# Final combine phase re-tiled from batch pairs to four independently pipelined token tiles, with output stores issued from the scalar queue

A Trainium2 kernel in raw Bass, reviewed for correctness before it was run.

## The reference

~~~python
import numpy as np
import jax
import jax.numpy as jnp
def _softmax(x, axis=-1):
    return jax.nn.softmax(x, axis=axis)
def _gelu(x):
    return jax.nn.gelu(x, approximate=True)
def _silu(x):
    return jax.nn.silu(x)
def _sigmoid(x):
    return jax.nn.sigmoid(x)
def _layernorm(x, axis=-1, eps=1e-05):
    m = jnp.mean(x, axis=axis, keepdims=True)
    v = jnp.var(x, axis=axis, keepdims=True)
    return (x - m) / jnp.sqrt(v + eps)
def _scatter_add(tgt, idx, src, axis=0):
    return tgt.at[idx].add(src)
def _segment_sum(src, seg, n):
    return jax.ops.segment_sum(src, seg, n)
kernel_name = 'mk_adaln_d1_jaxref_r8_2598e1'
def setup_inputs(seed: int=0):
    np.random.seed(seed)
    _w = jnp.asarray
    def _L0_attn_setup():
        import jax, jax.numpy as jnp
        import numpy as np
        B, L, DIM = (2, 512, 256)
        HEAD_DIM = 128
        H = DIM // HEAD_DIM
        CHUNK = 64
        NS_STEPS = 2
        BASE_LR_INV = float(np.log(np.expm1(0.01)))
        def silu(x):
            return x * jax.nn.sigmoid(x)
        def silu_backprop(dy, x):
            s = jax.nn.sigmoid(x)
            return dy * s * (1.0 + x * (1.0 - s))
        def newtonschulz5(G, steps=NS_STEPS):
            a, b, c = (3.4445, -4.775, 2.0315)
            X = G.astype(jnp.bfloat16)
            X = X / (jnp.linalg.norm(X, axis=(1, 2), keepdims=True) + 1e-07)
            for _ in range(steps):
                A = X @ X.transpose(0, 2, 1)
                Bm = b * A + c * (A @ A)
                X = a * X + Bm @ X
            return X
        key = jax.random.key(seed)
        ks = jax.random.split(key, 8)
        gain = np.sqrt(2.0)
        x = jax.random.normal(ks[0], (B, L, DIM), jnp.float32)
        w0 = jax.random.normal(ks[1], (H, HEAD_DIM, HEAD_DIM), jnp.float32) * (gain / np.sqrt(HEAD_DIM))
        w1 = jax.random.normal(ks[2], (H, HEAD_DIM, HEAD_DIM), jnp.float32) * (gain / np.sqrt(HEAD_DIM))
        w2 = jax.random.normal(ks[3], (H, HEAD_DIM, HEAD_DIM), jnp.float32) * (gain / np.sqrt(HEAD_DIM))
        W_qkv = jax.random.normal(ks[4], (DIM, 3 * DIM), jnp.float32) / np.sqrt(DIM)
        W_lr = jax.random.normal(ks[5], (DIM, 3 * H), jnp.float32) / np.sqrt(DIM)
        b_lr = jnp.zeros((3 * H,), jnp.float32)
        W_proj = jax.random.normal(ks[6], (DIM, DIM), jnp.float32) / np.sqrt(DIM)
        onorm_w = jnp.ones((HEAD_DIM,), jnp.float32)
        return {'x': x, 'w0': w0, 'w1': w1, 'w2': w2, 'W_qkv': W_qkv, 'W_lr': W_lr, 'b_lr': b_lr, 'W_proj': W_proj, 'onorm_w': onorm_w}
    _L0_attn_in = _L0_attn_setup()
    def _L0_ffn_setup():
        import jax, jax.numpy as jnp
        import numpy as np
        TOP_K = 6
        CAP_FACTOR = 2
        def _shared_swiglu(x, wg, wu, wd):
            return jax.nn.silu(x @ wg.T) * (x @ wu.T) @ wd.T
        key = jax.random.key(seed)
        ks = jax.random.split(key, 8)
        B, S, D, E, F, FS = (4, 256, 256, 64, 176, 352)
        scale = jnp.float32(0.02)
        return {'hidden_states': jax.random.normal(ks[0], (B, S, D), jnp.float32), 'gate_w': jax.random.normal(ks[1], (E, D), jnp.float32) * scale, 'w_gate': jax.random.normal(ks[2], (E, F, D), jnp.float32) * scale, 'w_up': jax.random.normal(ks[3], (E, F, D), jnp.float32) * scale, 'w_down': jax.random.normal(ks[4], (E, D, F), jnp.float32) * scale, 'sh_gate': jax.random.normal(ks[5], (FS, D), jnp.float32) * scale, 'sh_up': jax.random.normal(ks[6], (FS, D), jnp.float32) * scale, 'sh_down': jax.random.normal(ks[7], (D, FS), jnp.float32) * scale}
    _L0_ffn_in = _L0_ffn_setup()
    _L0_c = _w((lambda *s: np.random.randn(*s).astype(np.float32) * 0.05)(16, 256))
    _L0_wmod = _w((lambda *s: np.random.randn(*s).astype(np.float32) * 0.05)(256, 6 * 256) * 256 ** (-0.5))
    _d = {'L0_attn_x': _L0_attn_in['x'], 'L0_attn_w0': _L0_attn_in['w0'], 'L0_attn_w1': _L0_attn_in['w1'], 'L0_attn_w2': _L0_attn_in['w2'], 'L0_attn_W_qkv': _L0_attn_in['W_qkv'], 'L0_attn_W_lr': _L0_attn_in['W_lr'], 'L0_attn_b_lr': _L0_attn_in['b_lr'], 'L0_attn_W_proj': _L0_attn_in['W_proj'], 'L0_attn_onorm_w': _L0_attn_in['onorm_w'], 'L0_ffn_gate_w': _L0_ffn_in['gate_w'], 'L0_ffn_w_gate': _L0_ffn_in['w_gate'], 'L0_ffn_w_up': _L0_ffn_in['w_up'], 'L0_ffn_w_down': _L0_ffn_in['w_down'], 'L0_ffn_sh_gate': _L0_ffn_in['sh_gate'], 'L0_ffn_sh_up': _L0_ffn_in['sh_up'], 'L0_ffn_sh_down': _L0_ffn_in['sh_down'], 'L0_c': _L0_c, 'L0_wmod': _L0_wmod}
    _x0 = _d['L0_attn_x']
    _d['L0_attn_x'] = jax.random.normal(jax.random.fold_in(jax.random.key(seed), 1), (16, 256, 256), dtype=_x0.dtype)
    del _x0
    return _d
def reference(L0_attn_x, L0_attn_w0, L0_attn_w1, L0_attn_w2, L0_attn_W_qkv, L0_attn_W_lr, L0_attn_b_lr, L0_attn_W_proj, L0_attn_onorm_w, L0_ffn_gate_w, L0_ffn_w_gate, L0_ffn_w_up, L0_ffn_w_down, L0_ffn_sh_gate, L0_ffn_sh_up, L0_ffn_sh_down, L0_c, L0_wmod):
    def _L0_attn_ref(x, w0, w1, w2, W_qkv, W_lr, b_lr, W_proj, onorm_w):
        import jax, jax.numpy as jnp
        import numpy as np
        B, L, DIM = (2, 512, 256)
        HEAD_DIM = 128
        H = DIM // HEAD_DIM
        CHUNK = 64
        NS_STEPS = 2
        BASE_LR_INV = float(np.log(np.expm1(0.01)))
        def silu(x):
            return x * jax.nn.sigmoid(x)
        def silu_backprop(dy, x):
            s = jax.nn.sigmoid(x)
            return dy * s * (1.0 + x * (1.0 - s))
        def newtonschulz5(G, steps=NS_STEPS):
            a, b, c = (3.4445, -4.775, 2.0315)
            X = G.astype(jnp.bfloat16)
            X = X / (jnp.linalg.norm(X, axis=(1, 2), keepdims=True) + 1e-07)
            for _ in range(steps):
                A = X @ X.transpose(0, 2, 1)
                Bm = b * A + c * (A @ A)
                X = a * X + Bm @ X
            return X
        b, l, d = x.shape
        bh = b * H
        qkv = silu(x @ W_qkv)
        qkv = qkv.reshape(b, l, 3, H, HEAD_DIM).transpose(2, 0, 3, 1, 4).reshape(3, bh, l, HEAD_DIM)
        q, k, v = (qkv[0], qkv[1], qkv[2])
        q = q / (jnp.linalg.norm(q, axis=2, keepdims=True) + 1e-05)
        k = k / (jnp.linalg.norm(k, axis=2, keepdims=True) + 1e-05)
        lr = jax.nn.softplus(x @ W_lr + b_lr + BASE_LR_INV)
        lr = lr.reshape(b, l, 3, H, 1).transpose(2, 0, 3, 1, 4).reshape(3, bh, l, 1)
        lr0, lr1, lr2 = (lr[0], lr[1], lr[2])
        w0b = jnp.tile(w0, (b, 1, 1))
        w1b = jnp.tile(w1, (b, 1, 1))
        w2b = jnp.tile(w2, (b, 1, 1))
        w0n = jnp.linalg.norm(jax.lax.stop_gradient(w0b), axis=1, keepdims=True)
        w1n = jnp.linalg.norm(jax.lax.stop_gradient(w1b), axis=1, keepdims=True)
        w2n = jnp.linalg.norm(jax.lax.stop_gradient(w2b), axis=1, keepdims=True)
        nC = l // CHUNK
        def resh(t):
            return t.reshape(bh, nC, CHUNK, t.shape[-1]).transpose(1, 0, 2, 3)
        qc, kc, vc, l0c, l1c, l2c = map(resh, (q, k, v, lr0, lr1, lr2))
        def step(carry, inp):
            w0_, w1_, w2_ = carry
            qi, ki, vi, lr0i, lr1i, lr2i = inp
            gate = ki @ w0_
            hb = ki @ w2_
            sg = silu(gate)
            hidden = sg * hb
            dhidden = vi @ w1_.transpose(0, 2, 1)
            dhbm = dhidden * sg
            dgate = dhidden * hb
            dgba = silu_backprop(dgate, gate)
            w1g = newtonschulz5(jnp.einsum('bch,bcd->bhd', hidden * lr1i, vi))
            w0g = newtonschulz5(jnp.einsum('bcd,bch->bdh', ki * lr0i, dgba))
            w2g = newtonschulz5(jnp.einsum('bcd,bch->bdh', ki * lr2i, dhbm))
            w1_ = w1_ + w1g
            w0_ = w0_ + w0g
            w2_ = w2_ + w2g
            w0_ = w0_ / (jnp.linalg.norm(w0_, axis=1, keepdims=True) + 1e-05) * w0n
            w1_ = w1_ / (jnp.linalg.norm(w1_, axis=1, keepdims=True) + 1e-05) * w1n
            w2_ = w2_ / (jnp.linalg.norm(w2_, axis=1, keepdims=True) + 1e-05) * w2n
            oi = silu(qi @ w0_) * (qi @ w2_) @ w1_
            return ((w0_, w1_, w2_), oi)
        (_, _, _), out = jax.lax.scan(step, (w0b, w1b, w2b), (qc, kc, vc, l0c, l1c, l2c))
        out = out.transpose(1, 0, 2, 3).reshape(bh, l, HEAD_DIM)
        out = out * jax.lax.rsqrt(jnp.mean(out * out, axis=-1, keepdims=True) + 1e-05) * onorm_w
        out = out.reshape(b, H, l, HEAD_DIM).transpose(0, 2, 1, 3).reshape(b, l, d)
        return out @ W_proj
    def _L0_ffn_ref(hidden_states, gate_w, w_gate, w_up, w_down, sh_gate, sh_up, sh_down):
        import jax, jax.numpy as jnp
        import numpy as np
        TOP_K = 6
        CAP_FACTOR = 2
        def _shared_swiglu(x, wg, wu, wd):
            return jax.nn.silu(x @ wg.T) * (x @ wu.T) @ wd.T
        B, S, D = hidden_states.shape
        E = gate_w.shape[0]
        x = hidden_states.reshape(-1, D)
        N = x.shape[0]
        A = N * TOP_K
        C = CAP_FACTOR * ((A + E - 1) // E)
        scores = jax.nn.softmax(x @ gate_w.T, axis=-1)
        topk_w, topk_idx = jax.lax.top_k(scores, TOP_K)
        topk_w = topk_w / (topk_w.sum(-1, keepdims=True) + 1e-20)
        flat_e = topk_idx.reshape(-1)
        flat_w = topk_w.reshape(-1)
        order = jnp.argsort(flat_e)
        se = flat_e[order]
        st = order // TOP_K
        sw = flat_w[order]
        counts = jnp.bincount(flat_e, length=E)
        offsets = jnp.cumsum(counts) - counts
        pos = jnp.arange(A) - offsets[se]
        valid = pos < C
        pos_c = jnp.minimum(pos, C - 1)
        buf = jnp.zeros((E, C, D), x.dtype).at[se, pos_c].add(jnp.where(valid[:, None], x[st], jnp.zeros((), x.dtype)))
        g = jnp.einsum('ecd,efd->ecf', buf, w_gate)
        u = jnp.einsum('ecd,efd->ecf', buf, w_up)
        eo = jnp.einsum('ecf,edf->ecd', jax.nn.silu(g) * u, w_down)
        gathered = eo[se, pos_c] * (sw * valid.astype(sw.dtype))[:, None]
        y = jnp.zeros_like(x).at[st].add(gathered).reshape(B, S, D)
        return y + _shared_swiglu(hidden_states, sh_gate, sh_up, sh_down)
    x = L0_attn_x
    mod = (_silu(L0_c) @ L0_wmod).reshape(L0_c.shape[0], 6, 1, -1)
    sa, ca, ga, sb, cb, gb = (mod[:, 0], mod[:, 1], mod[:, 2], mod[:, 3], mod[:, 4], mod[:, 5])
    ga = (2 * (ga >= 0) - 1) * jnp.maximum(jnp.abs(ga), 0.25)
    gb = (2 * (gb >= 0) - 1) * jnp.maximum(jnp.abs(gb), 0.25)
    h = _layernorm(x, axis=-1) * (1 + ca) + sa
    x = x + ga * _L0_attn_ref(h, L0_attn_w0, L0_attn_w1, L0_attn_w2, L0_attn_W_qkv, L0_attn_W_lr, L0_attn_b_lr, L0_attn_W_proj, L0_attn_onorm_w)
    h = _layernorm(x, axis=-1) * (1 + cb) + sb
    x = x + gb * _L0_ffn_ref(h, L0_ffn_gate_w, L0_ffn_w_gate, L0_ffn_w_up, L0_ffn_w_down, L0_ffn_sh_gate, L0_ffn_sh_up, L0_ffn_sh_down)
    return x
_drawn_inputs = setup_inputs
def setup_inputs(seed=0):
    import zlib
    import numpy as np
    out = dict(_drawn_inputs(seed))
    spreads = {'L0_attn_b_lr': (0.0, 0.8), 'L0_attn_onorm_w': (1.0, 0.2)}
    factors = {'L0_ffn_gate_w': 8.0,
     'L0_ffn_w_gate': 8.0,
     'L0_ffn_w_up': 8.0,
     'L0_ffn_w_down': 8.0,
     'L0_ffn_sh_gate': 8.0,
     'L0_ffn_sh_up': 8.0,
     'L0_ffn_sh_down': 8.0}
    for name, (base, spread) in spreads.items():
        noise = np.random.default_rng([zlib.crc32(name.encode()), seed]).standard_normal(out[name].shape)
        drawn = base * np.exp(spread * noise) if base else spread * noise
        out[name] = jnp.asarray(drawn.astype(out[name].dtype))
    for name, factor in factors.items():
        out[name] = (out[name] * factor).astype(out[name].dtype)
    return out
~~~

## The kernel before

This version passed the check below.

Parts that the change does not touch are left out, as marked.

~~~python
from contextlib import ExitStack
import numpy as np
import concourse.bass as bass
from concourse import mybir
F32 = mybir.dt.float32
BF16 = mybir.dt.bfloat16
I32 = mybir.dt.int32
ACT = mybir.ActivationFunctionType
ALU = mybir.AluOpType
AX_X = mybir.AxisListType.X
P = 128
B, L, D = 16, 256, 256
H, HD = 2, 128
KD = D // P
N = B * L
UPB = L // P
NLR = 3 * H
CH = 64
NC = L // CH
BG = 4
NG = B // BG
E, TOPK = 64, 6
F, FS = 176, 352
CAP = 2 * ((N * TOPK + E - 1) // E)
CT = CAP // P
TT = N // P
NT = -(-((N * TOPK + E * (P - 1)) // P) // P) * P
WRING = 8
TILES_AHEAD = 8
ACT_SET = "sigmoid_and_others"
BASE_LR_INV = float(np.log(np.expm1(0.01)))
NS_A, NS_B, NS_C = 3.4375, -4.78125, 2.03125
BIG = float(1 << 17)
class PhaseSems:
# ... lines 35 to 38 left out
    def take(self, name):
        self.taken.append(self.nc.alloc_semaphore(name))
# ... lines 41 to 45 left out
class Sig:
    def __init__(self, sems, name, per, step=1, ahead=False):
        self.sem = sems.take(name)
        self.per, self.step, self.off = per, step, per if ahead else 0
    def prefill(self, eng):
        eng.sem_inc(self.sem, self.off * self.step)
    def at(self, it, j):
# ... lines 53 to 73 left out
def phase_modulation(nc, T):
    with ExitStack() as ctx:
        sems = ctx.enter_context(PhaseSems(nc))
        def sb(name, shape, dt=F32):
            return ctx.enter_context(nc.sbuf_tensor("m_" + name, shape, dt))
# ... lines 79 to 86 left out
        psM = ctx.enter_context(nc.psum_tensor("psM", [P, 3, 512], F32))
# ... lines 88 to 91 left out
        def _(sp):
# ... lines 93 to 95 left out
            sp.wait_ge(dve_done, 12)
            sp.dma_start(T["mod"].rearrange("b j d -> b (j d)"), mod[:, :, :].rearrange("b j d -> b (j d)")).then_inc(stored, 16)
            sp.wait_ge(stored, 16)
        @block.scalar
# ... lines 100 to 133 left out
def phase_qkv(nc, T):
    STATS, NORMALISE, MODULATE, TURNH, QKV, SILU, NORM, TURNY = range(8)
    ORDER = ((STATS, 0), (QKV, 1), (NORM, 2), (NORMALISE, 0), (MODULATE, 0), (TURNY, 2), (SILU, 1), (TURNH, 0))
    with ExitStack() as ctx:
        sems = ctx.enter_context(PhaseSems(nc))
        def sb(name, shape, dt=F32):
            return ctx.enter_context(nc.sbuf_tensor("q_" + name, shape, dt))
        def ps(name, shape, dt=F32):
            return ctx.enter_context(nc.psum_tensor("q_" + name, shape, dt))
        def sig(name, per, step=1, ahead=False):
            return Sig(sems, "q_" + name, per, step, ahead)
        ident = sb("ident", [P, P])
# ... lines 146 to 202 left out
        def _(sp):
# ... lines 204 to 210 left out
            sp.dma_start(wlr[:, :, :], T["wlr"].rearrange("(k p) n -> p k n", p=P)).then_inc(wload, 16)
            sp.dma_start(blr[:, :], T["blr"].rearrange("(a n) -> a n", a=1).broadcast_to([P, NLR])).then_inc(wload, 16)
            y_free.prefill(sp)
            out_t.prefill(sp)
# ... lines 215 to 265 left out
        def _(pe):
# ... lines 267 to 278 left out
            def qkv(it):
                pe.wait_ge(hTd.sem, hTd.at(it, 1))
                for u in range(UPB):
                    pe.wait_ge(yd.sem, yd.before(it, u + 1))
                    pe.wait_ge(zd.sem, zd.before(it, u + 1))
                    for lo, hi in ((0, 512), (512, 768)):
# ... lines 285 to 289 left out
            def turn_y(it):
                for u in range(UPB):
                    pe.wait_ge(qkd.sem, qkd.at(it, u + 1))
                    pe.wait_ge(tTd.sem, tTd.before(it, 2) if u == 0 else tTd.at(it, 1))
                    for j in range(3 * H):
                        mm = pe.transpose(psT[:, j * P:(j + 1) * P], y[:, u, j * P:(j + 1) * P], ident[:, :])
# ... lines 296 to 298 left out
        def _(act):
# ... lines 300 to 307 left out
            def sigmoid(it):
                for u in range(UPB):
                    act.wait_ge(qps.sem, qps.at(it, u + 1))
                    act.wait_ge(yd.sem, yd.before(it, u + 1))
                    act.activation(ex[:, u, :], psQ[:, u, 0:768], ACT.Sigmoid).then_inc(exd.sem, 1)
            def square(it):
                for u in range(UPB):
                    act.wait_ge(yd.sem, yd.at(it, u + 1))
                    act.wait_ge(ssd.sem, ssd.before(it, u + 1))
                    act.activation(sq[:, u, :], y[:, u, 0:2 * D], ACT.Square).then_inc(sqd.sem, 1)
# ... lines 318 to 324 left out
        def _(v):
# ... lines 326 to 329 left out
            def token_stats(it):
# ... lines 331 to 337 left out
                v.wait_ge(ag.sem, ag.at(it, 2))
                v.tensor_scalar(rstd[:, :], aggr[:, :, 1], 1e-5, None, ALU.add).then_inc(lv.sem, 1)
            def normalise(it):
                v.wait_ge(rs.sem, rs.at(it, 1))
# ... lines 342 to 345 left out
            def silu(it):
                v.wait_ge(y_free.sem, y_free.before(it, 1))
                for u in range(UPB):
                    v.wait_ge(exd.sem, exd.at(it, u + 1))
                    v.scalar_tensor_tensor(out=zl[:, u, :], in0=psQ[:, u, 768:768 + NLR], scalar=BASE_LR_INV,
                                           in1=blr[:, :], op0=ALU.add, op1=ALU.add).then_inc(zd.sem, 1)
                    v.tensor_tensor(y[:, u, :], psQ[:, u, 0:768], ex[:, u, :], ALU.mult).then_inc(yd.sem, 1)
            def sum_squares(it):
                for u in range(UPB):
# ... lines 355 to 357 left out
            def norm_qk(it):
                v.wait_ge(nrd.sem, nrd.at(it, 1))
                v.tensor_scalar(nrm[:, :, :], nrm[:, :, :], 1e-5, None, ALU.add).then_inc(n1.sem, 1)
                v.wait_ge(n1.sem, n1.at(it, 1))
                v.reciprocal(nrm[:, :, :], nrm[:, :, :]).then_inc(n2.sem, 1)
# ... lines 363 to 369 left out
def phase_rates(nc, T):
    with ExitStack() as ctx:
        sems = ctx.enter_context(PhaseSems(nc))
        z, a, lr = (ctx.enter_context(nc.sbuf_tensor(n, [P, TT * NLR], F32)) for n in ("rz", "ra", "rl"))
# ... lines 374 to 397 left out
def phase_fast_weights(nc, T):
    W1, W2, W0 = 0, 1, 2
    BETA = round(NS_B / NS_C * 64) / 64
    ALPHA = BETA * NS_C / NS_B
    LOTS, Q = 3, 4
    M = LOTS * Q
    STAGES = 16
    TOK, GRAD, TURN, GRAM, NORM, POLY, X2S, TURN2, GRAM2, POLY2, LAST, SQUARE, RENORM, BACK, READ, OUT = range(STAGES)
    LAG = 6
    ITS = NG * NC
    with ExitStack() as ctx:
        sems = ctx.enter_context(PhaseSems(nc))
        def sb(name, shape, dt=F32):
            return ctx.enter_context(nc.sbuf_tensor("f_" + name, shape, dt))
        def sig(name, per, step=1, ahead=False):
            return [Sig(sems, f"f_{name}{x}", per, step, ahead) for x in range(2)]
        identb = sb("identb", [P, P], BF16)
# ... lines 415 to 419 left out
        WT = sb("WT", [P, LOTS, 2, Q, P])
# ... lines 421 to 435 left out
        prod = ctx.enter_context(nc.psum_tensor("prod", [P, 2, LOTS, 512], F32))
        turn = ctx.enter_context(nc.psum_tensor("turn", [P, 2, 2 * 512], BF16))
# ... lines 438 to 655 left out
        def _(act):
# ... lines 657 to 689 left out
            def output(x, it):
                act.wait_ge(op[x].sem, op[x].at(it, 1))
                act.wait_ge(ofree[x].sem, ofree[x].before(it, 1))
                act.activation(ob[:, x, :], prod[:, x, 2, 0:D], ACT.Copy).then_inc(obd[x].sem, 1)
            both_chains(act, {TOK: sigmoid_gate, GRAD: evict(lambda x, m: X[:, x, m, :, :], gps, xd),
# ... lines 695 to 700 left out
        def _(v):
# ... lines 702 to 753 left out
            def norms(x, it):
                v.wait_ge(n1[x].sem, n1[x].at(it, 1))
                v.tensor_scalar(nb[:, x, :], nb[:, x, :], 1e-7, None, ALU.add).then_inc(n2[x].sem, 1)
                v.wait_ge(n2[x].sem, n2[x].at(it, 1))
                v.reciprocal(r[:, x, :], nb[:, x, :]).then_inc(rd[x].sem, 1)
# ... lines 759 to 776 left out
            def renorm(x, it):
                v.wait_ge(wn1[x].sem, wn1[x].at(it, 1))
                v.tensor_scalar(wnr[:, x, :], wnr[:, x, :], 1e-5, None, ALU.add).then_inc(wn2[x].sem, 1)
                v.wait_ge(wn2[x].sem, wn2[x].at(it, 1))
                v.reciprocal(wsc[:, x, :], wnr[:, x, :]).then_inc(wn3[x].sem, 1)
# ... lines 782 to 784 left out
                for m in range(LOTS):
                    W = WT[:, m, x, :, :]
# ... lines 787 to 796 left out
        def _(pool):
            pool.memset(half[:, :], 0.5).then_inc(consts, 1)
            for n, (dst, value) in enumerate(((identb, 1.0), (identf, 1.0), (beta_i, BETA))):
                pool.memset(dst[:, :], 0.0).then_inc(cleared, 1)
                pool.wait_ge(cleared, n + 1)
                pool.affine_select(out=dst[:, :], in_=dst[:, :], compare_op=ALU.not_equal, fill=value, base=0,
                                   pattern=[[-1, P]], channel_multiplier=1).then_inc(consts, 1)
# ... lines 804 to 809 left out
            def update(x, it):
                for m in range(LOTS):
                    W = WT[:, m, x, :, :]
# ... lines 813 to 831 left out
            for x in range(2):
                pool.wait_ge(out[x].sem, out[x].at(ITS - 1, 2))
def phase_project(nc, T):
    RMS, SCALE, TURNO, PROJ, STATS, NORMALISE, MODULATE, TURNH, GATE, HIDDEN, DOWN = range(11)
    ORDER = ((GATE, 2), (STATS, 1), (NORMALISE, 1), (MODULATE, 1), (HIDDEN, 2), (TURNH, 1), (RMS, 0),
             (SCALE, 0), (DOWN, 2), (TURNO, 0), (PROJ, 0))
    with ExitStack() as ctx:
        sems = ctx.enter_context(PhaseSems(nc))
        def sb(name, shape, dt=F32):
            return ctx.enter_context(nc.sbuf_tensor("p_" + name, shape, dt))
        def ps(name, shape, dt=F32):
            return ctx.enter_context(nc.psum_tensor("p_" + name, shape, dt))
        def sig(name, per, step=1, ahead=False):
            return Sig(sems, "p_" + name, per, step, ahead)
        KS = 3
        TAIL = FS - 2 * P
# ... lines 848 to 917 left out
        block = ctx.enter_context(nc.Block())
        def rows(name, b):
            return T[name].rearrange("(b u p) n -> b p u n", b=B, p=P)[bass.ds(b, 1), :, :, :].rearrange("b p u n -> (b p) u n")
        @block.sync
        def _(sp):
            def load_attn(b):
                sp.dma_start(x[:, :, :], T["x"].rearrange("b (u p) d -> b p u d", p=P)[bass.ds(b, 1), :, :, :]
                             .rearrange("b p u d -> (b p) u d")).then_inc(in1.sem, 16)
                sp.dma_start(o[:, :, :], rows("o", b)).then_inc(in1.sem, 16)
                sp.dma_start(ga[:, :], T["mod"][bass.ds(b, 1), 2, :].broadcast_to([P, D])).then_inc(in1.sem, 16)
            def load_norm(b):
                for j, dst in ((4, scale1), (3, shift)):
                    sp.dma_start(dst[:, :], T["mod"][bass.ds(b, 1), j, :].broadcast_to([P, D])).then_inc(in2.sem, 16)
            load_attn(0)
            load_norm(0)
# ... lines 933 to 940 left out
            def attn_done(it):
# ... lines 942 to 944 left out
                sp.sem_inc(carrier, 1)
                sp.dma_start(rows("x1", it), x1[:, :, :]).then_inc(out_x1.sem, 16)
                load_attn((it + 1) % B)
            def norm_done(it):
# ... lines 949 to 951 left out
                sp.sem_inc(carrier, 1)
                sp.dma_start(rows("h2", it), h2[:, :, :]).then_inc(out_h2.sem, 16)
                load_norm((it + 1) % B)
            def shared_free(it):
                sp.wait_ge(out_sh.sem, out_sh.before(it, 2))
                sp.sem_inc(sh_free.sem, 1)
            def shared_done(it):
                sp.wait_ge(lgd.sem, lgd.at(it, 2))
                sp.sem_inc(carrier, 1)
                sp.dma_start(rows("logits", it), lg[:, :, :]).then_inc(out_sh.sem, 16)
                sp.wait_ge(shd.sem, shd.at(it, 2))
                sp.sem_inc(carrier, 1)
                sp.dma_start(rows("sh", it), sh[:, :, :]).then_inc(out_sh.sem, 16)
            pipelined(sp, B, ORDER, {PROJ: attn_done, MODULATE: norm_done, HIDDEN: shared_free, DOWN: shared_done})
            sp.wait_ge(in1.sem, in1.at(B, 3))
# ... lines 967 to 971 left out
        def _(pool):
# ... lines 973 to 978 left out
            def residual(it):
                pool.wait_ge(pgd.sem, pgd.at(it, 1))
                pool.wait_ge(x1_free.sem, x1_free.at(it, 1))
                pool.tensor_tensor(x1[:, :, :], pg[:, :, :], x[:, :, :], ALU.add).then_inc(x1d.sem, 1)
            def stats_root(it):
                pool.wait_ge(rs1.sem, rs1.at(it, 1))
# ... lines 985 to 997 left out
        def _(pe):
# ... lines 999 to 1034 left out
            def down(it):
                for u in range(UPB):
                    pe.wait_ge(hsd.sem, hsd.at(it, u + 1))
                    pe.wait_ge(hstd.sem, hstd.before(it, 2) if u == 0 else hstd.at(it, 1))
                    for k in range(KS):
                        n = P if k < 2 else TAIL
                        mm = pe.transpose(psT[0:n, k * P:(k + 1) * P], hs[:, u, k * P:k * P + n], ident[:, :])
                    mm.then_inc(hstp.sem, 1)
                for u in range(UPB):
                    pe.wait_ge(hstd.sem, hstd.at(it, u + 1))
                    pe.wait_ge(shd.sem, shd.before(it, 2) if u == 0 else shd.at(it, 1))
                    for k in range(KS):
                        n = P if k < 2 else TAIL
# ... lines 1048 to 1051 left out
        def _(act):
# ... lines 1053 to 1069 left out
            def evict_shared(it):
# ... lines 1071 to 1075 left out
                for u in range(UPB):
                    act.wait_ge(dp.sem, dp.at(it, u + 1))
                    act.activation(sh[:, u, :], psD[:, 0:D], ACT.Copy).then_inc(shd.sem, 1)
            pipelined(act, B, ORDER, {TURNO: evict_o, TURNH: evict_h, HIDDEN: sigmoid, DOWN: evict_shared})
        @block.vector
        def _(v):
# ... lines 1082 to 1086 left out
            def rms(it):
# ... lines 1088 to 1091 left out
                v.wait_ge(ossd.sem, ossd.at(it, 1))
                v.tensor_scalar(oss[:, :], oss[:, :], HD * 1e-5, None, ALU.add).then_inc(or1.sem, 1)
            def scale_o(it):
                v.wait_ge(or2.sem, or2.at(it, 1))
                v.wait_ge(otp.sem, otp.before(it, 1))
                v.tensor_tensor(on[:, :, :].rearrange("p u (h d) -> p (u h) d", d=HD),
                                o[:, :, :].rearrange("p u (h d) -> p (u h) d", d=HD),
                                ors[:, :].unsqueeze(2).broadcast_to([P, 4, HD]), ALU.mult).then_inc(ond.sem, 1)
            def gate_attn(it):
                v.wait_ge(pp.sem, pp.at(it, 1))
                v.tensor_tensor(pg[:, :, :], psP[:, :, :], ga[:, :].unsqueeze(1).broadcast_to([P, UPB, D]),
                                ALU.mult).then_inc(pgd.sem, 1)
            def token_stats(it):
                v.wait_ge(x1d.sem, x1d.at(it, 1))
                for u in range(UPB):
                    v.bn_stats(stats[:, u, :], x1[:, u, :]).then_inc(st.sem, 1)
                for u in range(UPB):
                    v.wait_ge(st.sem, st.at(it, u + 1))
                    v.sem_inc(carrier, 1)
                    v.bn_aggr(aggr[:, u, :], stats[:, u, :]).then_inc(ag.sem, 1)
                v.wait_ge(ag.sem, ag.at(it, 2))
                v.tensor_scalar(rstd[:, :], aggr[:, :, 1], 1e-5, None, ALU.add).then_inc(rs1.sem, 1)
            def normalise(it):
                v.wait_ge(rs.sem, rs.at(it, 1))
# ... lines 1116 to 1129 left out
def phase_route(nc, T, dest, wk, slots, need, freed):
    EP = E + 2
    with ExitStack() as ctx:
        sems = ctx.enter_context(PhaseSems(nc))
        def sb(name, shape, dt=F32):
            return ctx.enter_context(nc.sbuf_tensor("t_" + name, shape, dt))
# ... lines 1136 to 1142 left out
        M = sb("M", [P, TT, E])
# ... lines 1144 to 1165 left out
        psC = ctx.enter_context(nc.psum_tensor("t_psC", [P, 4, 512], F32))
        psI = ctx.enter_context(nc.psum_tensor("t_psI", [P, NT], F32))
        psE = ctx.enter_context(nc.psum_tensor("t_psE", [P, 512], F32))
# ... lines 1169 to 1175 left out
        def _(sp):
            sp.dma_start(lg[:, :, :], T["logits"].rearrange("(t p) e -> p t e", p=P)).then_inc(s_in, 16)
            sp.wait_ge(s_pool, 1)
            sp.dma_start(T["table"].rearrange("(p n) a -> p (n a)", p=P), pad[:, :]).then_inc(s_pad, 16)
            sp.wait_ge(s_scat, 16 * TT * TOPK)
            sp.dma_start(tab[:, :, :], T["table"].rearrange("(c p n) a -> p c (n a)", c=NT // P, p=P)).then_inc(s_tab, 16)
            sp.wait_ge(s_tab, 16)
        @block.vector
        def _(v):
            n = [0]
            def step(ins, name=None):
                ins.then_inc(s_v, 1)
                n[0] += 1
# ... lines 1189 to 1282 left out
        def _(pe):
            pe.wait_ge(s_low, 3)
            pe.wait_ge(s_v, marks["masks"])
            for c in range(4):
                tiles = slice(8 * c, 8 * c + 8)
                pe.matmul(psC[:, c, :], low[:, :], Mb[:, tiles, :].rearrange("p t e -> p (t e)"), start=True, stop=False)
                mm = pe.matmul(psC[:, c, :], ones[:, :], Mc[:, tiles, :].rearrange("p t e -> p (t e)"), start=False, stop=True)
            pe.matmul(psE[:, 0:E], ones[:, :], Mb[:, TT - 1, :], start=True, stop=False)
            pe.matmul(psE[:, 0:E], ones[:, :], Mc[:, TT - 1, :], start=False, stop=True).then_inc(s_cnt, 1)
            pe.wait_ge(s_id, 2)
            pe.wait_ge(s_v, marks["texp"])
            for c in range(NT // P):
                mm = pe.matmul(psE[0:1, (c + 1) * P:(c + 2) * P], texp[:, c:c + 1], ident[:, :], start=True, stop=True)
            mm.then_inc(s_need, 1)
            pe.wait_ge(s_tab, 16)
            for c in range(NT // P):
                mm = pe.transpose(psI[:, c * P:(c + 1) * P], tab[:, c, :], ident[:, :])
            mm.then_inc(s_tp, 1)
        @block.gpsimd
        def _(pool):
            pool.memset(pad[:, :], float(2 * N)).then_inc(s_pool, 1)
            pool.iota(tcol[:, :], pattern=[[P, NT // P]], base=0, channel_multiplier=1,
                      allow_small_or_imprecise_dtypes=True).then_inc(s_pool, 1)
            pool.iota(tokid[:, :], pattern=[[P, TT]], base=0, channel_multiplier=1,
# ... lines 1307 to 1312 left out
            pool.wait_ge(s_pad, 16)
            pool.wait_ge(s_v, marks["dest"])
            for t in range(TT):
                for k in range(TOPK):
                    pool.indirect_dma_start(out=T["table"], out_offset=bass.IndirectOffsetOnAxis(dest[:, t, k:k + 1], 0),
                                            in_=tokid[:, t:t + 1], in_offset=None,
                                            bounds_check=NT * P - 1, oob_is_err=False).then_inc(s_scat, 16)
def phase_experts(nc, T, slots, need, freed):
    NB = WRING
    TI = 8
    TAIL = F - P
    GB = 8
    OB = 4
    NI = NT // TI
    with ExitStack() as ctx:
        sems = ctx.enter_context(PhaseSems(nc))
        def sb(name, shape, dt=F32):
            return ctx.enter_context(nc.sbuf_tensor("e_" + name, shape, dt))
        def ps(name, shape, dt=F32):
            return ctx.enter_context(nc.psum_tensor("e_" + name, shape, dt))
        ident = sb("ident", [P, P])
        wgu = sb("wgu", [P, NB, KD, 2 * F])
        wd = sb("wd", [P, NB, 2, D])
        xg = [sb(f"xg{i}", [P, D]) for i in range(GB)]
        idx = sb("idx", [P, TI], I32)
        zero = sb("zero", [P, TI // 2], I32)
        xT = sb("xT", [P, 2, KD, P])
        sgm = sb("sgm", [P, 2, F])
        hh = sb("hh", [P, 2, F])
        hT = sb("hT", [P, 2, 2, P])
        eo = sb("eo", [P, OB, D])
        psX = ps("psX", [P, 2, 512])
        psGU = ps("psGU", [P, 2, 512])
        psH = ps("psH", [P, 2, 512])
        psD = ps("psD", [P, 2, 512])
        id_done, cleared, carrier, a_carrier, w_in, ready = (sems.take("e_" + n) for n in (
            "ident", "cleared", "carrier", "a_carrier", "w_in", "ready"))
        gi = [sems.take(f"e_gi{i}") for i in range(GB)]
        out = [sems.take(f"e_out{i}") for i in range(OB)]
        idxd = sems.take("e_idx")
        xp, xd, gup, sgd, h1, hd, hp, htd, dp, eod = (sems.take("e_" + n) for n in (
            "xp", "x", "gup", "sg", "h1", "h", "hp", "ht", "dp", "eo"))
        block = ctx.enter_context(nc.Block())
        eov = T["eo"].rearrange("(r p) n -> r p n", p=P)
        def thru(n):
            return TILES_AHEAD + 1 + n
        def steps(eng, step, after):
            for n in range(TI):
                step(n, n % TI)
            with eng.Fori(1, NI) as it:
                for j in range(TI):
                    step(it * TI + j, j)
            for n in range(NT, NT + after):
                step(n, n % TI)
        def real(n, lag):
            return not isinstance(n, int) or 0 <= n - lag < NT
        @block.sync
        def _(sp):
            with sp.Fori(0, E) as ex:
                sp.wait_ge(dp, sp.value_load(freed[0:1, bass.ds(ex, 1)], min_val=1, max_val=TILES_AHEAD + NT))
                sp.sem_inc(carrier, 1)
                buf = ex % NB
                for c, key in enumerate(("wgT", "wuT")):
                    sp.dma_start(wgu[:, bass.ds(buf, 1), :, c * F:(c + 1) * F].rearrange("p b k n -> p (b k) n"),
# ... lines 1377 to 1385 left out
        def _(pool):
            make_identity(nc, pool, ident[:, :], id_done)
            pool.memset(zero[:, :], 0).then_inc(cleared, 1)
            for i in range(GB):
                pool.memset(xg[i][:, :], 0.0).then_inc(cleared, 1)
            pool.wait_ge(cleared, GB + 1)
            with pool.Fori(0, NI) as it:
                for j in range(TI):
                    n = it * TI + j
                    if j % 4 == 0:
                        pool.wait_ge(xp, thru(n - 5))
                        pool.tensor_tensor(idx[:, j:j + 4], slots[:, bass.ds(n, 4)], zero[:, :], ALU.add).then_inc(idxd, 1)
                        pool.wait_ge(idxd, it * 2 + (j // 4 + 1))
                    pool.wait_ge(xp, thru(n - GB))
                    pool.sem_inc(carrier, 1)
                    pool.indirect_dma_start(out=xg[j % GB][:, :], out_offset=None, in_=T["h2"],
                                            in_offset=bass.IndirectOffsetOnAxis(idx[:, j:j + 1], 0),
                                            bounds_check=N - 1, oob_is_err=False).then_inc(gi[j % GB], 16)
        @block.tensor
        def _(pe):
# ... lines 1406 to 1409 left out
            def turn_x(n, j):
                pe.wait_ge(gi[j % GB], (n - j) // TI * 16 + 16 if isinstance(n, int) else (n - j + TI) * (16 // TI))
                pe.wait_ge(xd, thru(n - 2))
                for k in range(KD):
                    mm = pe.transpose(psX[:, j % 2, k * P:(k + 1) * P], xg[j % GB][:, k * P:(k + 1) * P], ident[:, :])
                mm.then_inc(xp, 1)
            def expert_of(n):
                return pe.value_load(need[0:1, n:n + 1] if isinstance(n, int) else need[0:1, bass.ds(n, 1)],
                                     min_val=1, max_val=E)
            def gate_up(n, j):
# ... lines 1420 to 1423 left out
                for k in range(KD):
                    mm = pe.matmul(psGU[:, j % 2, 0:2 * F], xT[:, j % 2, k, :],
                                   wgu[:, bass.ds((e1 + (NB - 1)) % NB, 1), k, :].rearrange("p b n -> p (b n)"),
                                   start=(k == 0), stop=(k == KD - 1))
                mm.then_inc(gup, 1)
# ... lines 1429 to 1433 left out
            def down(n, j):
                e1 = expert_of(n)
                pe.wait_ge(htd, thru(n))
                pe.wait_ge(eod, thru(n - 2))
                buf = bass.ds((e1 + (NB - 1)) % NB, 1)
                pe.matmul(psD[:, j % 2, 0:D], hT[:, j % 2, 0, :], wd[:, buf, 0, :].rearrange("p b n -> p (b n)"),
                          start=True, stop=False)
                pe.matmul(psD[:, j % 2, 0:D], hT[0:TAIL, j % 2, 1, :], wd[0:TAIL, buf, 1, :].rearrange("p b n -> p (b n)"),
                          start=False, stop=True).then_inc(dp, 1)
            def step(n, j):
                if real(n, 0):
# ... lines 1445 to 1453 left out
        def _(act):
# ... lines 1455 to 1459 left out
            def round_of(n, j):
                return n // OB * 16 if isinstance(n, int) else (n - j % OB) * (16 // OB)
            def step(n, j):
                if real(n, 0):
                    act.wait_ge(xp, thru(n))
                    act.wait_ge(gup, thru(n - 2))
                    act.activation(xT[:, j % 2, :, :].rearrange("p k t -> p (k t)"), psX[:, j % 2, 0:KD * P],
                                   ACT.Copy).then_inc(xd, 1)
                if real(n, 1):
                    b = (j - 1) % 2
                    act.wait_ge(gup, thru(n - 1))
                    act.activation(sgm[:, b, :], psGU[:, b, 0:F], ACT.Sigmoid).then_inc(sgd, 1)
                if real(n, 3):
                    m, b = n - 3, (j - 3) % TI
                    act.wait_ge(dp, thru(m))
                    act.wait_ge(out[b % OB], round_of(m, b) + 16)
                    act.activation(eo[:, b % OB, :], psD[:, b % 2, 0:D], ACT.Copy).then_inc(eod, 1)
                if real(n, 4):
                    m, b = n - 4, (j - 4) % TI
                    act.wait_ge(eod, thru(m))
                    act.sem_inc(a_carrier, 1)
                    dst = eov[m, :, :] if isinstance(m, int) else eov[bass.ds(m, 1), :, :].rearrange("r p n -> (r p) n")
                    act.dma_start(dst, eo[:, b % OB, :]).then_inc(out[b % OB], 16)
            steps(act, step, 4)
            for b in range(OB):
                act.wait_ge(out[b], 16 * (NT // OB + 1))
        @block.vector
        def _(v):
            for s in (sgd, h1, hd, htd):
                v.sem_inc(s, TILES_AHEAD)
            def step(n, j):
                if real(n, 1):
                    m, b = n - 1, (j - 1) % 2
                    v.wait_ge(hp, thru(m))
                    v.wait_ge(dp, thru(m - 2))
                    v.tensor_copy(hT[:, b, 0, :], psH[:, b, 0:P])
                    v.tensor_copy(hT[0:TAIL, b, 1, :], psH[0:TAIL, b, P:2 * P]).then_inc(htd, 1)
                if real(n, 0):
                    b = j % 2
                    v.wait_ge(sgd, thru(n))
                    v.tensor_tensor(sgm[:, b, :], psGU[:, b, 0:F], sgm[:, b, :], ALU.mult).then_inc(h1, 1)
                    v.wait_ge(h1, thru(n))
                    v.wait_ge(hp, thru(n - 2))
                    v.tensor_tensor(hh[:, b, :], psGU[:, b, F:2 * F], sgm[:, b, :], ALU.mult).then_inc(hd, 1)
            steps(v, step, 1)
def phase_combine(nc, T, dest, wk):
    with ExitStack() as ctx:
        sems = ctx.enter_context(PhaseSems(nc))
        def sb(name, shape, dt=F32):
            return ctx.enter_context(nc.sbuf_tensor("c_" + name, shape, dt))
        def sig(name, per, step=1, ahead=False):
            return Sig(sems, "c_" + name, per, step, ahead)
        idx = sb("idx", [P, UPB, 8], I32)
        zero = sb("zero", [P, 8], I32)
        g = [sb(f"g{i}", [P, TOPK, D]) for i in range(UPB)]
        x1 = sb("x1", [P, UPB, D])
        sh = sb("sh", [P, UPB, D])
        gb = sb("gb", [P, D])
        acc = sb("acc", [P, UPB, D])
        y = sb("y", [P, UPB, D])
        cleared, carrier = (sems.take("c_" + n) for n in ("cleared", "carrier"))
        l_in = sig("in", 3, 16)
        idxd = sig("idx", UPB)
        gi = [sig(f"gi{u}", TOPK, 16) for u in range(UPB)]
        accd = [sig(f"acc{u}", TOPK, ahead=True) for u in range(UPB)]
        m1 = sig("m1", 1)
        yd = sig("y", 1, ahead=True)
        out = sig("out", 1, 16)
        ofree = sig("ofree", 1, ahead=True)
        block = ctx.enter_context(nc.Block())
        def rows(name, b):
            return T[name].rearrange("(b u p) n -> b p u n", b=B, p=P)[bass.ds(b, 1), :, :, :].rearrange("b p u n -> (b p) u n")
        @block.sync
        def _(sp):
            ofree.prefill(sp)
            with sp.Fori(0, B) as it:
                sp.wait_ge(yd.sem, yd.before(it, 1))
                sp.sem_inc(carrier, 1)
                sp.dma_start(x1[:, :, :], rows("x1", it)).then_inc(l_in.sem, 16)
                sp.dma_start(sh[:, :, :], rows("sh", it)).then_inc(l_in.sem, 16)
                sp.dma_start(gb[:, :], T["mod"][bass.ds(it, 1), 5, :].broadcast_to([P, D])).then_inc(l_in.sem, 16)
                sp.wait_ge(yd.sem, yd.at(it, 1))
                sp.sem_inc(carrier, 1)
                sp.dma_start(T["out"].rearrange("b (u p) d -> b p u d", p=P)[bass.ds(it, 1), :, :, :]
                             .rearrange("b p u d -> (b p) u d"), y[:, :, :]).then_inc(out.sem, 16)
                sp.wait_ge(out.sem, out.at(it, 1))
                sp.sem_inc(ofree.sem, 1)
        @block.gpsimd
        def _(pool):
            pool.memset(zero[:, :], 0).then_inc(cleared, 1)
            for u in range(UPB):
                pool.memset(g[u][:, :, :], 0.0).then_inc(cleared, 1)
            pool.wait_ge(cleared, UPB + 1)
            with pool.Fori(0, B) as it:
                for u in range(UPB):
                    pool.wait_ge(accd[u].sem, accd[u].before(it, TOPK))
                    pool.tensor_tensor(idx[:, u, :], dest[:, bass.ds(it * UPB + u, 1), :].rearrange("p a b -> p (a b)"),
                                       zero[:, :], ALU.add).then_inc(idxd.sem, 1)
                    pool.wait_ge(idxd.sem, idxd.at(it, u + 1))
                    pool.sem_inc(carrier, 1)
                    for k in range(TOPK):
                        pool.indirect_dma_start(out=g[u][:, k, :], out_offset=None, in_=T["eo"],
                                                in_offset=bass.IndirectOffsetOnAxis(idx[:, u, k:k + 1], 0),
                                                bounds_check=NT * P - 1, oob_is_err=False).then_inc(gi[u].sem, 16)
        @block.vector
        def _(v):
            for u in range(UPB):
                accd[u].prefill(v)
            yd.prefill(v)
            with v.Fori(0, B) as it:
                v.wait_ge(l_in.sem, l_in.at(it, 3))
                v.wait_ge(yd.sem, yd.before(it, 1))
                for u in range(UPB):
                    v.wait_ge(gi[u].sem, gi[u].at(it, TOPK))
                for k in range(TOPK):
                    for u in range(UPB):
                        w = wk[:, k, bass.ds(it * UPB + u, 1)]
                        if k:
                            v.wait_ge(accd[u].sem, accd[u].at(it, k))
                        v.scalar_tensor_tensor(out=acc[:, u, :], in0=g[u][:, k, :], scalar=w,
                                               in1=(acc if k else sh)[:, u, :], op0=ALU.mult, op1=ALU.add).then_inc(accd[u].sem, 1)
                for u in range(UPB):
                    v.wait_ge(accd[u].sem, accd[u].at(it, TOPK))
                v.tensor_tensor(acc[:, :, :], acc[:, :, :], gb[:, :].unsqueeze(1).broadcast_to([P, UPB, D]), ALU.mult).then_inc(m1.sem, 1)
                v.wait_ge(m1.sem, m1.at(it, 1))
                v.wait_ge(ofree.sem, ofree.before(it, 1))
                v.tensor_tensor(y[:, :, :], acc[:, :, :], x1[:, :, :], ALU.add).then_inc(yd.sem, 1)
SCRATCH_KIND = "Internal"
def scratch_shapes():
    return {"mod": (B, 6, D), "kv": (N, 2 * D), "lr": (N, NLR), "zlr": (N, NLR), "qkvT": (3 * H, HD, N),
            "o": (N, D), "x1": (N, D), "h2": (N, D), "sh": (N, D), "logits": (N, E),
            "table": (NT * P, 1), "eo": (NT * P, D)}
def program(nc, T):
    phase_modulation(nc, T)
    phase_qkv(nc, T)
    phase_rates(nc, T)
    phase_fast_weights(nc, T)
    phase_project(nc, T)
    with ExitStack() as ctx:
        dest = ctx.enter_context(nc.sbuf_tensor("dest", [P, TT, 8], I32))
        wk = ctx.enter_context(nc.sbuf_tensor("wk", [P, TOPK, TT], F32))
        slots = ctx.enter_context(nc.sbuf_tensor("slots", [P, NT], I32))
        need = ctx.enter_context(nc.sbuf_tensor("need", [1, NT], I32))
        freed = ctx.enter_context(nc.sbuf_tensor("freed", [1, E], I32))
        phase_route(nc, T, dest, wk, slots, need, freed)
        phase_experts(nc, T, slots, need, freed)
        phase_combine(nc, T, dest, wk)
_INS = [("x", "L0_attn_x", None), ("w0", "L0_attn_w0", None), ("w1", "L0_attn_w1", None), ("w2", "L0_attn_w2", None),
        ("w0T", "L0_attn_w0", (0, 2, 1)), ("w1T", "L0_attn_w1", (0, 2, 1)), ("w2T", "L0_attn_w2", (0, 2, 1)),
        ("wqkv", "L0_attn_W_qkv", None), ("wlr", "L0_attn_W_lr", None), ("blr", "L0_attn_b_lr", None),
        ("wproj", "L0_attn_W_proj", None), ("onorm", "L0_attn_onorm_w", None),
        ("gateT", "L0_ffn_gate_w", (1, 0)), ("wgT", "L0_ffn_w_gate", (0, 2, 1)), ("wuT", "L0_ffn_w_up", (0, 2, 1)),
        ("wdT", "L0_ffn_w_down", (0, 2, 1)), ("sgT", "L0_ffn_sh_gate", (1, 0)), ("suT", "L0_ffn_sh_up", (1, 0)),
        ("sdT", "L0_ffn_sh_down", (1, 0)), ("cT", "L0_c", (1, 0)), ("wmod", "L0_wmod", None)]
def kernel(**inputs):
    import numpy as _np
    import concourse.bacc as _bacc
    from concourse import mybir as _mybir
    from concourse.bass_utils import run_bass_kernel_spmd as _run
    nc = _bacc.Bacc("TRN2", target_bir_lowering=False, num_devices=1)
    arrays, tensors = {}, {}
    for key, name, perm in _INS:
        a = _np.asarray(inputs[name])
        a = _np.ascontiguousarray(a if perm is None else _np.transpose(a, perm))
        arrays[f"in_{key}"] = a
        tensors[key] = nc.dram_tensor(f"in_{key}", a.shape, _mybir.dt.from_np(a.dtype), kind="ExternalInput").ap()
    for key, shape in scratch_shapes().items():
        tensors[key] = nc.dram_tensor(f"scratch_{key}", shape, F32, kind=SCRATCH_KIND).ap()
    tensors["out"] = nc.dram_tensor("out_0_dram", (B, L, D), F32, kind="ExternalOutput").ap()
    program(nc, tensors)
    r = _run(nc, [arrays], core_ids=[0])
    return r.results[0]["out_0_dram"]
~~~

## The change

The combine phase now works on 32 token tiles of 128 rows, four in flight. Each tile has its own slice of the index, gather, residual, shared-expert, gate, accumulator and output buffers, and its own set of semaphores. Loads stay on the sync queue and gathers on gpsimd, while the stores move to the scalar queue so that a store no longer holds up the next load. The vector engine finishes one tile at a time, and the store semaphore, prefilled by one round, replaces the separate `ofree` signal.

~~~diff
--- before.py
+++ after.py
@@ -1502,89 +1502,89 @@
                     v.wait_ge(hp, thru(n - 2))
                     v.tensor_tensor(hh[:, b, :], psGU[:, b, F:2 * F], sgm[:, b, :], ALU.mult).then_inc(hd, 1)
             steps(v, step, 1)
 def phase_combine(nc, T, dest, wk):
+    NB = 4
+    ITS = TT // NB
     with ExitStack() as ctx:
         sems = ctx.enter_context(PhaseSems(nc))
         def sb(name, shape, dt=F32):
             return ctx.enter_context(nc.sbuf_tensor("c_" + name, shape, dt))
         def sig(name, per, step=1, ahead=False):
-            return Sig(sems, "c_" + name, per, step, ahead)
-        idx = sb("idx", [P, UPB, 8], I32)
+            return [Sig(sems, f"c_{name}{i}", per, step, ahead) for i in range(NB)]
+        idx = sb("idx", [P, NB, 8], I32)
         zero = sb("zero", [P, 8], I32)
-        g = [sb(f"g{i}", [P, TOPK, D]) for i in range(UPB)]
-        x1 = sb("x1", [P, UPB, D])
-        sh = sb("sh", [P, UPB, D])
-        gb = sb("gb", [P, D])
-        acc = sb("acc", [P, UPB, D])
-        y = sb("y", [P, UPB, D])
+        g = [sb(f"g{i}", [P, TOPK, D]) for i in range(NB)]
+        x1, sh, gb, acc, y = (sb(n, [P, NB, D]) for n in ("x1", "sh", "gb", "acc", "y"))
         cleared, carrier = (sems.take("c_" + n) for n in ("cleared", "carrier"))
         l_in = sig("in", 3, 16)
-        idxd = sig("idx", UPB)
-        gi = [sig(f"gi{u}", TOPK, 16) for u in range(UPB)]
-        accd = [sig(f"acc{u}", TOPK, ahead=True) for u in range(UPB)]
+        idxd = sig("idx", 1)
+        gi = sig("gi", TOPK, 16)
+        accd = sig("acc", TOPK, ahead=True)
         m1 = sig("m1", 1)
         yd = sig("y", 1, ahead=True)
-        out = sig("out", 1, 16)
-        ofree = sig("ofree", 1, ahead=True)
+        out = sig("out", 1, 16, ahead=True)
         block = ctx.enter_context(nc.Block())
-        def rows(name, b):
-            return T[name].rearrange("(b u p) n -> b p u n", b=B, p=P)[bass.ds(b, 1), :, :, :].rearrange("b p u n -> (b p) u n")
+        def rows(name, n):
+            return T[name].rearrange("(n p) d -> n p d", p=P)[bass.ds(n, 1), :, :].rearrange("n p d -> (n p) d")
         @block.sync
         def _(sp):
-            ofree.prefill(sp)
-            with sp.Fori(0, B) as it:
-                sp.wait_ge(yd.sem, yd.before(it, 1))
-                sp.sem_inc(carrier, 1)
-                sp.dma_start(x1[:, :, :], rows("x1", it)).then_inc(l_in.sem, 16)
-                sp.dma_start(sh[:, :, :], rows("sh", it)).then_inc(l_in.sem, 16)
-                sp.dma_start(gb[:, :], T["mod"][bass.ds(it, 1), 5, :].broadcast_to([P, D])).then_inc(l_in.sem, 16)
-                sp.wait_ge(yd.sem, yd.at(it, 1))
-                sp.sem_inc(carrier, 1)
-                sp.dma_start(T["out"].rearrange("b (u p) d -> b p u d", p=P)[bass.ds(it, 1), :, :, :]
-                             .rearrange("b p u d -> (b p) u d"), y[:, :, :]).then_inc(out.sem, 16)
-                sp.wait_ge(out.sem, out.at(it, 1))
-                sp.sem_inc(ofree.sem, 1)
+            with sp.Fori(0, ITS) as it:
+                for i in range(NB):
+                    n = it * NB + i
+                    sp.wait_ge(yd[i].sem, yd[i].before(it, 1))
+                    sp.sem_inc(carrier, 1)
+                    sp.dma_start(x1[:, i, :], rows("x1", n)).then_inc(l_in[i].sem, 16)
+                    sp.dma_start(sh[:, i, :], rows("sh", n)).then_inc(l_in[i].sem, 16)
+                    sp.dma_start(gb[:, i, :], T["mod"][bass.ds(it * (NB // UPB) + i // UPB, 1), 5, :].broadcast_to([P, D])).then_inc(l_in[i].sem, 16)
+        @block.scalar
+        def _(act):
+            for i in range(NB):
+                out[i].prefill(act)
+            with act.Fori(0, ITS) as it:
+                for i in range(NB):
+                    act.wait_ge(yd[i].sem, yd[i].at(it, 1))
+                    act.sem_inc(carrier, 1)
+                    act.dma_start(T["out"].rearrange("b (u p) d -> (b u) p d", p=P)[bass.ds(it * NB + i, 1), :, :]
+                                  .rearrange("n p d -> (n p) d"), y[:, i, :]).then_inc(out[i].sem, 16)
+            for i in range(NB):
+                act.wait_ge(out[i].sem, out[i].at(ITS - 1, 1))
         @block.gpsimd
         def _(pool):
             pool.memset(zero[:, :], 0).then_inc(cleared, 1)
-            for u in range(UPB):
-                pool.memset(g[u][:, :, :], 0.0).then_inc(cleared, 1)
-            pool.wait_ge(cleared, UPB + 1)
-            with pool.Fori(0, B) as it:
-                for u in range(UPB):
-                    pool.wait_ge(accd[u].sem, accd[u].before(it, TOPK))
-                    pool.tensor_tensor(idx[:, u, :], dest[:, bass.ds(it * UPB + u, 1), :].rearrange("p a b -> p (a b)"),
-                                       zero[:, :], ALU.add).then_inc(idxd.sem, 1)
-                    pool.wait_ge(idxd.sem, idxd.at(it, u + 1))
+            for i in range(NB):
+                pool.memset(g[i][:, :, :], 0.0).then_inc(cleared, 1)
+            pool.wait_ge(cleared, NB + 1)
+            with pool.Fori(0, ITS) as it:
+                for i in range(NB):
+                    pool.wait_ge(accd[i].sem, accd[i].before(it, TOPK))
+                    pool.tensor_tensor(idx[:, i, :], dest[:, bass.ds(it * NB + i, 1), :].rearrange("p a b -> p (a b)"),
+                                       zero[:, :], ALU.add).then_inc(idxd[i].sem, 1)
+                    pool.wait_ge(idxd[i].sem, idxd[i].at(it, 1))
                     pool.sem_inc(carrier, 1)
                     for k in range(TOPK):
-                        pool.indirect_dma_start(out=g[u][:, k, :], out_offset=None, in_=T["eo"],
-                                                in_offset=bass.IndirectOffsetOnAxis(idx[:, u, k:k + 1], 0),
-                                                bounds_check=NT * P - 1, oob_is_err=False).then_inc(gi[u].sem, 16)
+                        pool.indirect_dma_start(out=g[i][:, k, :], out_offset=None, in_=T["eo"],
+                                                in_offset=bass.IndirectOffsetOnAxis(idx[:, i, k:k + 1], 0),
+                                                bounds_check=NT * P - 1, oob_is_err=False).then_inc(gi[i].sem, 16)
         @block.vector
         def _(v):
-            for u in range(UPB):
-                accd[u].prefill(v)
-            yd.prefill(v)
-            with v.Fori(0, B) as it:
-                v.wait_ge(l_in.sem, l_in.at(it, 3))
-                v.wait_ge(yd.sem, yd.before(it, 1))
-                for u in range(UPB):
-                    v.wait_ge(gi[u].sem, gi[u].at(it, TOPK))
-                for k in range(TOPK):
-                    for u in range(UPB):
-                        w = wk[:, k, bass.ds(it * UPB + u, 1)]
+            for i in range(NB):
+                accd[i].prefill(v)
+                yd[i].prefill(v)
+            with v.Fori(0, ITS) as it:
+                for i in range(NB):
+                    v.wait_ge(l_in[i].sem, l_in[i].at(it, 3))
+                    v.wait_ge(gi[i].sem, gi[i].at(it, TOPK))
+                    for k in range(TOPK):
                         if k:
-                            v.wait_ge(accd[u].sem, accd[u].at(it, k))
-                        v.scalar_tensor_tensor(out=acc[:, u, :], in0=g[u][:, k, :], scalar=w,
-                                               in1=(acc if k else sh)[:, u, :], op0=ALU.mult, op1=ALU.add).then_inc(accd[u].sem, 1)
-                for u in range(UPB):
-                    v.wait_ge(accd[u].sem, accd[u].at(it, TOPK))
-                v.tensor_tensor(acc[:, :, :], acc[:, :, :], gb[:, :].unsqueeze(1).broadcast_to([P, UPB, D]), ALU.mult).then_inc(m1.sem, 1)
-                v.wait_ge(m1.sem, m1.at(it, 1))
-                v.wait_ge(ofree.sem, ofree.before(it, 1))
-                v.tensor_tensor(y[:, :, :], acc[:, :, :], x1[:, :, :], ALU.add).then_inc(yd.sem, 1)
+                            v.wait_ge(accd[i].sem, accd[i].at(it, k))
+                        v.scalar_tensor_tensor(out=acc[:, i, :], in0=g[i][:, k, :], scalar=wk[:, k, bass.ds(it * NB + i, 1)],
+                                               in1=(acc if k else sh)[:, i, :], op0=ALU.mult, op1=ALU.add).then_inc(accd[i].sem, 1)
+                    v.wait_ge(accd[i].sem, accd[i].at(it, TOPK))
+                    v.tensor_tensor(acc[:, i, :], acc[:, i, :], gb[:, i, :], ALU.mult).then_inc(m1[i].sem, 1)
+                    v.wait_ge(m1[i].sem, m1[i].at(it, 1))
+                    v.wait_ge(out[i].sem, out[i].before(it, 1))
+                    v.tensor_tensor(y[:, i, :], acc[:, i, :], x1[:, i, :], ALU.add).then_inc(yd[i].sem, 1)
 SCRATCH_KIND = "Internal"
 def scratch_shapes():
     return {"mod": (B, 6, D), "kv": (N, 2 * D), "lr": (N, NLR), "zlr": (N, NLR), "qkvT": (3 * H, HD, N),
             "o": (N, D), "x1": (N, D), "h2": (N, D), "sh": (N, D), "logits": (N, E),
~~~

## The check

The check is the build for the chip, then a run in the instruction-level simulator with its race detector on. The run must end, and the outputs must be finite and agree with the reference within bounds. The ways it can end:

A. it passes
B. a data race: two accesses to the same memory (SBUF, PSUM or DRAM) that nothing orders, a PSUM bank conflict among them
C. a semaphore race: a wait that different increments can meet, or an increment or clear that is not ordered with a wait and can change what the wait sees
D. deadlock or hang: instructions wait on each other for ever, whether the build finds the cycle, the simulator stops, or the run times out
E. NaN or inf turns up in an output or on the way
F. wrong values: finite, but they differ from the reference by more than the check allows
G. a read of memory that was never written or still holds another tile's data, or an access out of bounds
H. the build refuses the kernel: no space, an operand or instruction that the hardware rules do not allow, or a check of the builder such as low-precision accumulation
I. the chip stops the program with an error

## The review, before the run

The body of `Sig.at` and `Sig.before` is not shown. Existing uses fit `at = (off + it*per + j)*step`, with `before` one trip earlier, and the counts below assume that.

**acc, the place deserving least trust.** The old vector loop had `v.wait_ge(yd.sem, yd.before(it, 1))` ahead of its accumulates, so the last read of `acc` had finished before `k = 0` overwrote it. That wait is gone. `v.wait_ge(l_in[i].sem, l_in[i].at(it, 3))` remains, and the loads behind it are issued only after `sp.wait_ge(yd[i].sem, yd[i].before(it, 1))`. The chain is y add of trip it-1, `yd[i]`, SP, three loads, `l_in[i]`, vector. All three loads sit behind the `carrier` increment that holds the wait, so the order is kept transitively. Within a trip, each `k` waits `accd[i].at(it, k)`, the multiply waits for all six and the add waits `m1[i]`.

**y and out.** `out[i]` has per 1, step 16, ahead, and act prefills it with 16.
- The vector wait at trip 0 is 16, met by the prefill alone. At trip 1 it is 32, met only by the prefill plus the whole first store.
- The second store needs `yd[i].at(1, 1)`, which comes after that wait, so no other increments can meet it.
- The closing wait `out[i].at(ITS - 1, 1)` is (1+7+1)*16 = 144, and 16 + 8*16 = 144 arrives.
- Prefilling a DMA semaphore is not new: `out_t.prefill(sp)` does it in `phase_qkv`, which passed.

**yd.** The vector engine prefills 1. SP waits it+1 and act waits it+2. After trip it the value is it+2. Both waiters are served.

**x1, sh, gb.** SP reloads slice `i` only after `yd[i]` of the previous trip. By then the vector engine has waited on `accd` and `m1`, so the reads of `sh` and `gb` are complete as well. Three loads of 16 make 48 per trip, and `l_in[i].at(it, 3)` is 48*(it+1). The next trip's loads cannot start early enough to fill that count.

**g and idx.** Pool waits `accd[i].before(it, TOPK)`: 6 at trip 0, from the prefill, then 12 and so on. That proves all six accumulates are done, and therefore that the six gathers which read `idx[:, i, :]` are done. `gi[i]` gains 96 per trip and is waited in full. `idxd[i]` has per 1 and is waited at it+1. `cleared` receives NB+1 increments and is waited at NB+1.

**carrier.** SP, act and pool all increment it and nothing in this phase waits on it. SP and pool already shared it.

**Deadlock.** All four engines walk tiles in the same `(it, i)` order. A tile depends only on the same slot one trip back, and the prefills open trip 0. No cycle was found.

**Phase end.** Act drains all stores. The loads and gathers of the last trip are covered by the vector waits. No DMA is left outstanding.

**Indices.** `it*NB + i` reaches 31, inside TT = 32. The mod row `it*2 + i//2` equals n//2 and reaches 15, inside B = 16. For `out`, the batch stride 65536 is twice the tile stride 32768, so `(b u)` merges. The row order matches `(n p)` in x1 and sh, and the tile index of `dest` and `wk`.

**Space.** `g` takes 24 KiB per partition and the five [P, 4, 256] buffers take 20 KiB. The phase uses 2 + 28 semaphores. Each signal list gives its four semaphores distinct names.

**Hardware rules.** There is no PSUM in this phase. Vector operands all start at partition 0. A DMA issued from ACT is HWDGE, as the Trainium skill's "DMA: Bandwidth & Descriptors" says, and this store neither casts nor accumulates.

**Numerics.** Per row the operations and their order are unchanged: shared output plus six weighted terms, times the gate, plus the residual. All of it is fp32, and `g` is still cleared before the first gather.

Chances: A 91%, B 3%, C 2%, D 1%, E 0.3%, F 1%, G 0.4%, H 1%, I 0.3%.

Forecast: A

## The result

The version passed the check.

## Which parts matter

Each of these was run through the same check:

- the change without its part at lines 1511 to 1546 (from `return Sig(sems, "c_" + name, per, step, ahead)`) of the kernel before: was refused by the build ("IndexError: list index out of range /   line 1627, in kernel: program(nc, tensors) /   line 1604, in program: phase_combine(nc, T, dest, wk)")

## Why

The version passed, so each explanation below is a reading of the code that the pass agrees with. Except where the one partial run is cited, every slip named is not run. `Sig.at` and `Sig.before` are left out of the print. The counts assume a prefill of `per`, with `before` one trip behind `at`.

**Trip counts.** TT is 32 and NB is 4, so ITS is 8. The four engines that the phase uses loop `Fori(0, ITS)` over the same four slots.

**acc and the load buffers.** The vector engine no longer waits on `yd` itself before its first accumulate. The order runs through the loads instead.
- SP waits `sp.wait_ge(yd[i].sem, yd[i].before(it, 1))` before it reloads slot `i`.
- The vector engine then waits `v.wait_ge(l_in[i].sem, l_in[i].at(it, 3))`.
- So the previous trip's final add, which reads `acc` and `x1` and raises `yd[i]`, has finished before either is overwritten.
- That add follows the multiply through `m1[i]`, and the multiply follows all six accumulates through `accd[i]`. The reads of `gb` and `sh` are therefore complete too.

Dropping the SP wait would have let loads overwrite `x1`, `sh` and `gb` while they were still being read. It would also have removed this semaphore chain from one trip to the next.

**y.** `out = sig("out", 1, 16, ahead=True)` starts each slot at 16. The vector wait before writing `y[:, i, :]` is 16 on trip 0 and 32 on trip 1. Reaching 32 takes the prefill and the whole of the first store. The second store cannot help, because act waits for the `yd[i]` increment that follows that vector wait. Without the prefill, the vector engine would wait on trip 0 for a store that itself waits for the vector engine. Act's closing wait is 16 + 8·16 = 144, which is exactly what arrives.

**g and idx.** Pool refills a slot after `accd[i].before(it, TOPK)`, that is, after six accumulates of the previous trip. The vector engine waits for all six gathers, 96 increments per trip. Had the slots shared one `gi` or `l_in`, another slot's completions could have filled a wait early. One semaphore per slot removes that possibility.

**Addresses.** The row tile is `it * NB + i`, which reaches 31. The gate row is `it * (NB // UPB) + i // UPB`, the tile number halved, which reaches 15 of 16 batches. Using the tile number itself there would have picked wrong rows and run past the batch count.

**The part left out.** With the old declarations and the old sync block restored, and the scalar block gone with that part, the build raised "IndexError: list index out of range". The old `g` holds UPB = 2 tensors, while the new gpsimd code runs `for i in range(NB): pool.memset(g[i][:, :, :], 0.0)`. Index 2 is the first one out of range. The message as shown goes no deeper than the call of `phase_combine`, so this exact statement is inferred.

That run shows that storage and its users must change together. It never reached the simulator, so it tests no wait. No run removes the `out` prefill, the SP wait or act's closing wait by itself, and none gives the time of either version.

## On a chip

The simulator pass does not show whether four tiles in flight are faster on a chip, and no timing is shown. The Trainium skill's "DMA: Bandwidth & Descriptors" says that DMAs issued from different engines share the same 16 DMA engines, so moving the stores to the scalar queue does not by itself add bandwidth.

## The review in hindsight

The forecast of A was right. The deciding step was the one on `acc`. The review noticed that the vector engine's own `yd` wait was gone and closed the gap through the chain "`yd[i]`, SP, three loads, `l_in[i]`, vector". It also showed with 16, 32 and 144 that no other increments could meet the waits on `out`.

One support was weaker than it looked. The review took `out_t.prefill(sp)` as proof that a DMA semaphore had been prefilled before, but the declaration of `out_t` is left out. The experts phase gives better printed evidence. There `act.wait_ge(out[b % OB], round_of(m, b) + 16)` asks for 16 before the first store of each buffer, and the closing wait is `16 * (NT // OB + 1)`, so a round ahead must already be on a DMA semaphore. The conclusion does not change.

## What to carry to other kernels

When a phase is cut into independent slots, check that every buffer, semaphore and consumer loop moved to the new slot count together; here, restoring the old declarations and sync block under the new gpsimd and vector loops made the build fail. When a direct wait disappears, look for a chain through another engine that still covers every buffer it protected. Give each slot in flight its own DMA semaphore and wait for the full count, because the Trainium skill's "DMA: Bandwidth & Descriptors" reports that two DMAs in flight on one semaphore can satisfy a wait before the earlier one has landed.
